# Six-layer causal linear-attention transformer with int8 final projection

A Trainium2 kernel in raw Bass, and a series of changes to it. Each change is traced through the code, then its result is given.

A first pass normalises 16 blocks of 512 tokens and stores each one in token layout (`x_tok`) and feature layout (`x_dim`). Each of six layers is then run as a software pipeline: step `u` computes the front of block `u + 1` (projections, features, key-value sums), the attention of block `u` and the back of block `u - 1` (output projection, feed-forward, layer norms). The tensor engine writes eight PSUM banks, `S` for scores and `PM` for everything else, while the scalar and vector engines drain them, the Pool engine post-processes results in SBUF and the sync engine loads the next layer's weights. Semaphores order all of it: `Clock.wait` turns a block index into an absolute count, and `take` makes the tensor engine wait for a bank's last reader before it writes there. A last pass quantises each block and multiplies it by the int8 weights.

## The inputs

The reference program's inputs, by name, type and shape:

~~~text
L0_attn_x: float32 [8, 1024, 128]
L0_attn_Wq: float32 [6, 128, 128]
L0_attn_bq: float32 [6, 128]
L0_attn_Wk: float32 [6, 128, 128]
L0_attn_bk: float32 [6, 128]
L0_attn_Wv: float32 [6, 128, 128]
L0_attn_bv: float32 [6, 128]
L0_attn_Wo: float32 [6, 128, 128]
L0_attn_bo: float32 [6, 128]
L0_attn_omega: float32 [6, 8, 8]
L0_attn_g1: float32 [6, 128]
L0_attn_be1: float32 [6, 128]
L0_attn_W1: float32 [6, 128, 512]
L0_attn_bf1: float32 [6, 512]
L0_attn_W2: float32 [6, 512, 128]
L0_attn_bf2: float32 [6, 128]
L0_attn_g2: float32 [6, 128]
L0_attn_be2: float32 [6, 128]
L0_ffn_weight_q: int8 [128, 128]
L0_ffn_weight_scale: float32 [128]
L0_ffn_bias: float32 [128]
~~~

## The kernel

This version passes the check below. Parts that the changes do not touch are left out, as marked.

~~~python
import concourse.bass as bass
from concourse import mybir
from contextlib import ExitStack
F32 = mybir.dt.float32
BF16 = mybir.dt.bfloat16
I8 = mybir.dt.int8
I32 = mybir.dt.int32
ALU = mybir.AluOpType
ACT = mybir.ActivationFunctionType
AX_X = mybir.AxisListType.X
P = 128
L = 6
H = 16
D = 8
M = 8
FE = 2 * M
NG = 2
CH = 4
T = CH * P
HC = P // 2
NH = 2 * CH
NB = 16
NPAIR = NB // 2
FF = 512
FB = FF // P
LN_EPS = 1e-5
ATT_EPS = 1e-6
Q_EPS = 1e-6
HEAD_SCALE = D ** -0.25
SQ_SCALE = (0.5 * D ** -0.5) ** 0.5
ROUND = 12582912.0
C_ID = 0
C_CAUSAL = C_ID + P
C_NORM = C_CAUSAL + HC
C_DEN = C_NORM + NG * P
C_STATE = C_DEN + NG * P
C_OM = C_STATE + P
C_EVEN = C_OM + NG * P
C_ODD = C_EVEN + 1
C_EPS = C_ODD + 1
C_POW = C_EPS + 4
C_ZERO = C_POW + 4
C_AEPS = C_ZERO + 1
C_ALL = C_AEPS + 1
V_BQ, V_BK, V_G1, V_BE1, V_G2, V_BE2, V_BF1 = 0, 1, 2, 3, 4, 5, 6
V_OM = V_BF1 + FB
NV = V_OM + M
R_BV, R_BO, R_G1, R_BE1, R_BF2, R_G2, R_BE2 = range(7)
NR = 7
W_Q, W_K, W_V, W_O, W_1, W_2 = 0, P, 2 * P, 3 * P, 4 * P, 4 * P + FF
W_ALL = 4 * P + 2 * FF
LOADS = 8
def build(nc, x, Wq, Wk, Wv, Wo, W1, W2, vectors, rows, wq_t, wscale, bias, const, out):
# ... lines 54 to 56 left out
    with ExitStack() as ctx:
        def sb(name, shape, dt=F32):
            return ctx.enter_context(nc.sbuf_tensor(name, shape, dt))
        def sem(name):
            return ctx.enter_context(nc.semaphore(name))
# ... lines 62 to 112 left out
        S = [ctx.enter_context(nc.psum_tensor(f"S{i}", [P, 512], F32)) for i in range(4)]
        PM = [ctx.enter_context(nc.psum_tensor(f"M{i}", [P, 512], F32)) for i in range(4)]
# ... lines 115 to 128 left out
        class Clock:
            def __init__(self, eng):
                self.eng, self.l, self.i = eng, None, None
            def wait(self, name, u, per, k):
                self.wait_pair(name, u, 2 * per, per * (u[1] % 2) + k)
            def wait_pair(self, name, u, per_pair, k):
                looped, c = u
                if not looped and c < 0:
                    return
                pair = self.l * NPAIR + c // 2 if not looped else self.l * NPAIR + self.i + c // 2
                if name in ("xdim_stored", "x_stored"):
                    pair = pair + NPAIR
                self.eng.wait_ge(s[name], pair * per_pair + k)
            def block(self, u):
                return self.i * 2 + u[1] if u[0] else u[1] % NB
            def incoming(self, u):
                return 0 if u[1] < 0 else self.l + 1
        def layers(eng, steps):
            ck = Clock(eng)
            def inner_steps():
                with eng.Fori(0, NPAIR - 1) as i:
                    ck.i = i
                    steps(ck, (True, 1), True, True, True)
                    steps(ck, (True, 2), True, True, True)
            eng.wait_ge(s["xdim_stored"], NB)
            eng.wait_ge(s["x_stored"], NB)
            ck.l = 0
            steps(ck, (False, -1), True, False, False, new_front=True, new_back=True)
            steps(ck, (False, 0), True, True, False)
            with eng.Fori(0, L - 1) as l:
                ck.l = l
                inner_steps()
                steps(ck, (False, NB - 1), True, True, True, new_front=True)
                steps(ck, (False, NB), True, True, True, new_back=True)
            ck.l = L - 1
            inner_steps()
            steps(ck, (False, NB - 1), False, True, True)
            steps(ck, (False, NB), False, False, True)
        def nxt(u, d):
            return (u[0], u[1] + d)
        def pairs(eng, body):
            body(0)
            with eng.Fori(1, NPAIR) as i:
                body(i)
        def wait_before(eng, name, value):
            if not (isinstance(value, int) and value == 0):
                eng.wait_ge(s[name], value)
        block = ctx.enter_context(nc.Block())
        @block.sync
        def _(sp):
            sp.dma_start(cst[:, :], const).then_inc(s["const_loaded"], 16)
            sp.dma_start(wi8[:, :], wq_t).then_inc(s["const_loaded"], 16)
            def load_x(b, p):
                sp.dma_start(xin[:, p, :].rearrange("p (n d) -> p n d", n=CH), x_v[b, :, :, :]).then_inc(s[f"x_loaded{p}"], 16)
            load_x(0, 0)
            load_x(1, 1)
            def load_layer(l):
                for dst, src in [
                    (w_next[:, W_Q:W_Q + P], Wq[l, :, :]), (w_next[:, W_K:W_K + P], Wk[l, :, :]),
                    (w_next[:, W_V:W_V + P], Wv[l, :, :]), (w_next[:, W_O:W_O + P], Wo[l, :, :]),
                    (w_next[:, W_1:W_1 + FF], W1[l, :, :]),
                    (w_next[:, W_2:W_2 + FF].rearrange("p (f n) -> p f n", f=FB), W2_v[l, :, :, :]),
                    (v_next[:, :], vectors[l, :, :]),
                    (r_next[:, :, :].rearrange("p a b -> p (a b)"), rows[l, :, :].to_broadcast([P, NR * P])),
                ]:
                    sp.dma_start(dst, src).then_inc(s["weights_loaded"], 16)
# ... lines 195 to 199 left out
            with sp.Fori(1, L) as l:
                sp.wait_ge(s["back_taken"], l * 3)
                load_layer(l)
            sp.wait_ge(s["xdim_stored"], (L + 1) * NB)
            sp.wait_ge(s["x_stored"], (L + 1) * NB)
            sp.dma_start(q_rows[:, 0, :], wscale.unsqueeze(0).to_broadcast([P, P])).then_inc(s["rows_loaded"], 16)
            sp.dma_start(q_rows[:, 1, :], bias.unsqueeze(0).to_broadcast([P, P])).then_inc(s["rows_loaded"], 16)
            def f_load(b, p):
                sp.dma_start(xin[:, p, :].rearrange("p (n d) -> p n d", n=CH), x_v[b, :, :, :]).then_inc(s[f"f_loaded{p}"], 16)
            def f_store(b, p):
                sp.dma_start(out_v[b, :, :, :], relu[:, 2 * p, :].rearrange("p (n d) -> p n d", n=CH)).then_inc(s[f"stored{p}"], 16)
# ... lines 211 to 213 left out
                for p in range(2):
                    sp.wait_ge(s["f_out"], i * 2 + p + 1)
                    f_store(i * 2 + p, p)
                    f_load(i * 2 + 2 + p, p)
            for b in (NB - 2, NB - 1):
                sp.wait_ge(s["f_out"], b + 1)
                f_store(b, b % 2)
            for p in range(2):
                sp.wait_ge(s[f"stored{p}"], 16 * NPAIR)
        @block.tensor
        def _(pe):
            mm = pe.matmul
            pe.wait_ge(s["const_loaded"], 32)
            def first_pass(i):
                for p in range(2):
                    pe.wait_ge(s["x_normed"], i * 2 + p + 1)
                    wait_before(pe, "xdim_stored", i * 2)
                    for n in range(CH):
                        last = pe.transpose(PM[p][:, n * P:(n + 1) * P], z_first[p][:, n * P:(n + 1) * P], ident)
                    last.then_inc(s["p0_transposed"], 1)
            pairs(pe, first_pass)
            def steps(ck, u, front, attend, back, new_front=False, new_back=False):
                f, b = nxt(u, 1), nxt(u, -1)
                before = nxt(u, -2)
                reader = {0: [("xdim_stored", before, 1, 1)], 1: [("xdim_stored", before, 1, 1)],
                          2: [("xdim_stored", before, 1, 1)], 3: [("att_stored", b, 4, 4)]}
                if attend:
                    reader[0].append(("kv_masked", u, 2, 2))
                    reader[1].append(("den_shifted", u, 1, 1))
                    reader[2].append(("kv_masked", u, 2, 1))
                def take(bank, *new):
                    for r in reader[bank]:
                        ck.wait(*r)
                    reader[bank] = [new]
                pf, pa, pb = f[1] % 2, u[1] % 2, b[1] % 2
                def scores(n):
                    if n == 0:
                        ck.wait("features_ready", u, 4, 4)
                        ck.wait("q_masked", u, 4, 4)
                    for r in range(4):
                        if n:
                            ck.wait("pw_ready", u, 16, 4 * (n - 1) + r + 1)
                        else:
                            ck.wait("pw_ready", b, 16, 12 + r + 1)
                    for g in range(NG):
                        for r in range(4):
                            rows = slice(32 * r, 32 * r + 32)
                            for h in range(2):
                                half = slice(n * P + HC * h, n * P + HC * (h + 1))
                                last = mm(S[r][HC * h:HC * (h + 1), g * P:(g + 1) * P].rearrange("p (v t) -> p v t", v=2),
                                          kf[rows, pa, g, half], qm[rows, pa, g, :, half], start=True, stop=True,
                                          tile_position=(32 * r, HC * h))
                            if g == NG - 1:
                                last.then_inc(s["scores_ready"], 1)
                def values(n, h):
                    if h == 0:
                        ck.wait("pw_ready", u, 16, 4 * n + 4)
                        if n == 0:
                            ck.wait("v_stored", u, 4, 4)
                            ck.wait_pair("state_ready", u, 2 * NH - 1, NH if pa == 0 else 2 * NH - 1)
                        take(3, "att_stored", u, 4, n + 1)
                    else:
                        ck.wait("half_attended", u, 4, n + 1)
                    keys = slice(HC * h, HC * (h + 1))
                    to = slice(n * P + HC * h, n * P + HC * (h + 1))
                    for t in range(4):
                        mm(PM[3][32 * t:32 * t + 32, to], state[:, pa, 2 * n + h, 32 * t:32 * t + 32],
                           qf[:, pa, t // 2, to], start=True, stop=False, tile_position=(0, 32 * t))
                    for si in range(4):
                        for t in range(4):
                            head = 4 * t + si
                            g, r, v = head // 8, head % 8 // 2, head % 2
                            last = mm(PM[3][32 * t:32 * t + 32, to], vbd[keys, pa, n, t, 32 * si:32 * si + 32],
                                      pw[keys, n % 2, r, g * P + v * HC:g * P + (v + 1) * HC],
                                      start=False, stop=(si == 3), tile_position=(HC * h, 32 * t))
                    last.then_inc(s[("half_attended", "attended")[h]], 1)
                if attend:
                    scores(0)
                if new_front:
                    m = ck.incoming(u)
                    pe.wait_ge(s["weights_loaded"], (m + 1) * (16 * LOADS))
                    for bank in (1, 2):
                        for r in reader[bank]:
                            ck.wait(*r)
                    for j in range(2):
                        last = pe.transpose(PM[1][:, j * P:(j + 1) * P], w_next[:, (W_Q, W_K)[j]:(W_Q, W_K)[j] + P], ident)
                    last.then_inc(s["wT_ready"], 1)
                if back:
                    pe.wait_ge(s["back_taken"], ck.l * 3 + 3)
                    ck.wait("att_stored", b, 4, 4)
                    take(0, "t1_added", b, 1, 1)
                    for n in range(CH):
                        last = mm(PM[0][:, n * P:(n + 1) * P], a_dim[:, n * P:(n + 1) * P],
                                  w_cur[:, W_O:W_O + P], start=True, stop=True)
                    last.then_inc(s["o_projected"], 1)
                if new_front:
                    pe.wait_ge(s["wT_stored"], m + 1)
                    pe.wait_ge(s["om_ready"], m + 1)
                    for j in range(2):
                        mm(PM[1][:, j * NG * P:(j + 1) * NG * P], wqk_T[:, j * P:(j + 1) * P], om_pm,
                           start=True, stop=True)
                    for g in range(NG):
                        last = mm(PM[2][:, 2 * g:2 * g + 2], om_pm[:, g * P:(g + 1) * P], v_next[:, V_BQ:V_BQ + 2],
                                  start=True, stop=True)
                    last.then_inc(s["fused_ready"], 1)
                    pe.wait_ge(s["setup_done"], m * 3 + 3)
                    pe.wait_ge(s["front_taken"], m * 2 + 2)
                    reader[1], reader[2] = [], []
                if front:
                    ck.wait("xc_ready", f, 1, 1)
                    for j in range(2):
                        take(1 + j, "squared", f, 2, j + 1)
                        mm(PM[1 + j][:, :], w_cur[:, (W_Q, W_K)[j]:(W_Q, W_K)[j] + P], xc[:, pf, :],
                           start=True, stop=True).then_inc(s["projected"], 1)
                if attend:
                    values(0, 0)
                    scores(1)
                    values(0, 1)
                def logits(j, banks):
                    for g in range(NG):
                        take(banks[g], "features_ready", f, 4, 2 * j + g + 1)
                        mm(PM[banks[g]][:, :], w_feat[:, j, g * P:(g + 1) * P], xc[:, pf, :], start=True, stop=False)
                        if g == 0:
                            ck.wait("squared", f, 2, j + 1)
                        mm(PM[banks[g]][:, :], cst[:, C_NORM + g * P:C_NORM + (g + 1) * P], sq[:, j, :],
                           start=False, stop=True).then_inc(s["logits_ready"], 1)
                if front:
                    logits(0, (1, 2))
                if attend:
                    values(1, 0)
                if back:
                    ck.wait("z1_ready", b, 4, 4)
                    take(0, "h1_dim_ready", b, 1, 1)
                    for n in range(CH):
                        last = pe.transpose(PM[0][:, n * P:(n + 1) * P], z[:, n * P:(n + 1) * P], ident)
                    last.then_inc(s["z1_transposed"], 1)
                if attend:
                    values(1, 1)
                def hidden(k, bank):
                    take(bank, "relu_ready", b, 4, k + 1)
                    if k == 0:
                        ck.wait("h1_dim_ready", b, 1, 1)
                    mm(PM[bank][:, :], w_cur[:, W_1 + k * P:W_1 + (k + 1) * P], h1_dim[:, :],
                       start=True, stop=True).then_inc(s["hidden_ready"], 1)
                if front:
                    logits(1, (1, 2))
                if back:
                    for k in range(3):
                        hidden(k, k)
                if attend:
                    scores(2)
                if back:
                    hidden(3, 0)
                if front:
                    take(1, "v_stored", f, 4, 4)
                    for n in range(CH):
                        last = mm(PM[1][:, n * P:(n + 1) * P], xc[:, pf, n * P:(n + 1) * P], w_cur[:, W_V:W_V + P],
                                  start=True, stop=True)
                    last.then_inc(s["v_projected"], 1)
                def transpose_keys(g, bank):
                    ck.wait("features_ready", f, 4, 3 + g)
                    take(bank, "ktok_stored", f, 2, g + 1)
                    for n in range(CH):
                        last = pe.transpose(PM[bank][:, n * P:(n + 1) * P], kf[:, pf, g, n * P:(n + 1) * P], ident)
                    last.then_inc(s["k_transposed"], 1)
                if front:
                    transpose_keys(0, 2)
                if attend:
                    values(2, 0)
                if front:
                    transpose_keys(1, 0)
                if attend:
                    values(2, 1)
                if back:
                    ck.wait("relu_ready", b, 4, 4)
                    take(1, "t2_added", b, 1, 1)
                    for n in range(CH):
                        for k in range(FB):
                            last = mm(PM[1][:, n * P:(n + 1) * P], relu[:, k, n * P:(n + 1) * P],
                                      w_cur[:, W_2 + k * P:W_2 + (k + 1) * P], start=(k == 0), stop=(k == FB - 1))
                    last.then_inc(s["ff_down"], 1)
                if attend:
                    scores(3)
                def denominators(g):
                    if g == 0:
                        ck.wait("qk_ready", f, 2, 2)
                        take(1, "den_shifted", f, 1, 1)
                    last = mm(PM[1][:, :], cst[:, C_DEN + g * P:C_DEN + (g + 1) * P], qk[:, g, :],
                              start=(g == 0), stop=(g == NG - 1))
                    if g == NG - 1:
                        last.then_inc(s["den_ready"], 1)
                def keys_values(h, bank):
                    if h == 0:
                        ck.wait("ktok_stored", f, 2, 2)
                        ck.wait("v_stored", f, 4, 4)
                    take(bank, "kv_masked", f, 2, h + 1)
                    keys = slice(HC * h, HC * (h + 1))
                    for n in range(CH):
                        for g in range(NG):
                            last = mm(PM[bank][:, n * P + 64 * g:n * P + 64 * g + 64].rearrange("p (t s d) -> p t s d", t=2, s=4),
                                      ktok[keys, pf, g, n * P:(n + 1) * P],
                                      vbd[keys, pf, n, 2 * g:2 * g + 2, :].rearrange("p t (s c) -> p t s c", c=40)[:, :, :, 0:D],
                                      start=True, stop=True, tile_position=(HC * h, 0))
                    last.then_inc(s["kv_ready"], 1)
                for h in range(2):
                    if front:
                        denominators(h)
                        keys_values(h, (2, 0)[h])
                    if attend:
                        values(3, h)
                if back:
                    ck.wait("z2_ready", b, 4, 4)
                    take(2, "xdim_stored", b, 1, 1)
                    for n in range(CH):
                        last = pe.transpose(PM[2][:, n * P:(n + 1) * P], z[:, n * P:(n + 1) * P], ident)
                    last.then_inc(s["z2_transposed"], 1)
            layers(pe, steps)
            pe.wait_ge(s["xdim_stored"], (L + 1) * NB)
            pe.wait_ge(s["wi_ready"], 1)
            def last_pass(i):
                pe.wait_ge(s["f_q"], i + 1)
                wait_before(pe, "f_qT", i)
                for n in range(CH):
                    last = pe.transpose(PM[0][:, n * P:(n + 1) * P], h1[:, n * P:(n + 1) * P], ident)
                last.then_inc(s["f_transposed"], 1)
                pe.wait_ge(s["f_qT"], i + 1)
                wait_before(pe, "f_acc", i * CH)
                for n in range(CH):
                    last = mm(PM[1][:, n * P:(n + 1) * P], qT[:, n * P:(n + 1) * P], wi[:, :], start=True, stop=True)
                last.then_inc(s["f_mm"], 1)
            last_pass(0)
            with pe.Fori(1, NB) as i:
                last_pass(i)
        @block.scalar
        def _(act):
            with act.Fori(0, NPAIR) as i:
                for p in range(2):
                    act.wait_ge(s["x_normed"], i * 2 + p + 1)
                    act.activation(x_tok[:, i * 2 + p, :], z_first[p][:, :], ACT.Copy).then_inc(s["x_stored"], 1)
                    act.wait_ge(s["p0_transposed"], i * 2 + p + 1)
                    act.activation(x_dim[:, i * 2 + p, :], PM[p][:, :], ACT.Copy).then_inc(s["xdim_stored"], 1)
            def steps(ck, u, front, attend, back, new_front=False, new_back=False):
                f, b = nxt(u, 1), nxt(u, -1)
                pf = f[1] % 2
                def features(j, banks, dst):
                    for g in range(NG):
                        ck.wait("logits_ready", f, 4, 2 * j + g + 1)
                        act.activation(dst[:, pf, g, :], PM[banks[g]][:, :], ACT.Exp, bias=b_feat[:, g, j:j + 1])\
                            .then_inc(s["features_ready"], 1)
                if new_front:
                    m = ck.incoming(u)
                    act.wait_ge(s["weights_loaded"], (m + 1) * (16 * LOADS))
                    ck.wait("v_projected", u, 1, 1)
                    act.activation(w_cur[:, W_Q:W_O], w_next[:, W_Q:W_O], ACT.Copy).then_inc(s["front_taken"], 1)
                    ck.wait("v_stored", u, 4, 4)
                    act.activation(r_cur[:, R_BV, :], r_next[:, R_BV, :], ACT.Copy).then_inc(s["front_taken"], 1)
                    ck.wait("den_ready", u, 1, 1)
                    act.wait_ge(s["wT_ready"], m + 1)
                    act.activation(wqk_T, PM[1][:, 0:2 * P], ACT.Copy).then_inc(s["wT_stored"], 1)
                    act.activation(b_sq[:, :], v_next[:, V_BQ:V_BQ + 2], ACT.Copy, scale=SQ_SCALE).then_inc(s["setup_done"], 1)
                    act.wait_ge(s["fused_ready"], m + 1)
                    act.activation(w_feat[:, :, :].rearrange("p a b -> p (a b)"), PM[1][:, :], ACT.Copy).then_inc(s["setup_done"], 1)
                    act.activation(b_feat[:, :, :].rearrange("p a b -> p (a b)"), PM[2][:, 0:2 * NG], ACT.Copy)\
                        .then_inc(s["setup_done"], 1)
                    act.wait_ge(s["setup_done"], m * 3 + 3)
                if front:
                    ck.wait("v_projected", nxt(f, -2), 1, 1)
                    act.activation(xc[:, pf, :], x_dim[:, ck.block(f), :], ACT.Copy).then_inc(s["xc_ready"], 1)
                    ck.wait_pair("state_ready", u, 2 * NH - 1, NH if u[1] % 2 == 0 else 2 * NH - 1)
                    for j in range(2):
                        ck.wait("projected", f, 2, j + 1)
                        act.activation(sq[:, j, :], PM[1 + j][:, :], ACT.Square, bias=b_sq[:, j:j + 1], scale=SQ_SCALE)\
                            .then_inc(s["squared"], 1)
                    features(0, (1, 2), qf)
                if back:
                    ck.wait("z1_transposed", b, 1, 1)
                    act.activation(h1_dim[:, :], PM[0][:, :], ACT.Identity, bias=v_cur[:, V_BE1:V_BE1 + 1],
                                   scale=v_cur[:, V_G1:V_G1 + 1]).then_inc(s["h1_dim_ready"], 1)
                if front:
                    features(1, (1, 2), kf)
                if back:
                    for k, bank in enumerate((0, 1, 2, 0)):
                        ck.wait("hidden_ready", b, 4, k + 1)
                        act.activation(relu[:, k, :], PM[bank][:, :], ACT.Relu, bias=v_cur[:, V_BF1 + k:V_BF1 + k + 1])\
                            .then_inc(s["relu_ready"], 1)
                if front:
                    for g, bank in enumerate((2, 0)):
                        ck.wait("k_transposed", f, 2, g + 1)
                        act.activation(ktok[:, pf, g, :], PM[bank][:, :], ACT.Copy).then_inc(s["ktok_stored"], 1)
                if new_back:
                    m = ck.incoming(u)
                    ck.wait("ff_down", b, 1, 1)
                    act.activation(w_cur[:, W_O:W_ALL], w_next[:, W_O:W_ALL], ACT.Copy).then_inc(s["back_taken"], 1)
                if front:
                    ck.wait("rden_ready", u, 4, 4)
                    ck.wait("den_ready", f, 1, 1)
                    act.activation(den[:, :], PM[1][:, :], ACT.Identity, bias=cst[:, C_AEPS:C_AEPS + 1])\
                        .then_inc(s["den_shifted"], 1)
                if back:
                    ck.wait("z2_transposed", b, 1, 1)
                    act.activation(x_dim[:, ck.block(b), :], PM[2][:, :], ACT.Identity, bias=v_cur[:, V_BE2:V_BE2 + 1],
                                   scale=v_cur[:, V_G2:V_G2 + 1]).then_inc(s["xdim_stored"], 1)
                if new_back:
                    ck.wait("xdim_stored", b, 1, 1)
                    act.activation(v_cur[:, :], v_next[:, :], ACT.Copy).then_inc(s["back_taken"], 1)
                    ck.wait("x_stored", b, 1, 1)
                    act.activation(r_cur[:, R_BO:NR, :].rearrange("p a b -> p (a b)"),
                                   r_next[:, R_BO:NR, :].rearrange("p a b -> p (a b)"), ACT.Copy).then_inc(s["back_taken"], 1)
                    act.wait_ge(s["back_taken"], m * 3 + 3)
            layers(act, steps)
            def last_pass(i):
                act.wait_ge(s["f_transposed"], i + 1)
                wait_before(act, "f_mm", i)
                act.activation(qT, PM[0][:, :], ACT.Copy).then_inc(s["f_qT"], 1)
            last_pass(0)
            with act.Fori(1, NB) as i:
                last_pass(i)
        @block.vector
        def _(dve):
            v = nc.vector
            v.memset(vbd[:, :, :, :, :].rearrange("p a b c d -> p (a b c d)"), 0.0).then_inc(s["zeros_set"], 1)
            v.memset(state[:, 0, 0, :], 0.0).then_inc(s["zeros_set"], 1)
            dve.wait_ge(s["const_loaded"], 32)
            v.tensor_copy(wi[:, :], wi8[:, :].bitcast(I8)).then_inc(s["wi_ready"], 1)
            def norm_stats(src, half, cnt, s_stats, s_mv):
                for n in range(CH):
                    v.bn_stats(stats[:, n, :], src[:, n * P:(n + 1) * P]).then_inc(s[s_stats], 1)
                cnt(s_stats, CH)
                v.memset(spare[:, :], 0.0)
                for n in range(CH):
                    v.bn_aggr(mv[:, half, n, :], stats[:, n, :]).then_inc(s[s_mv], 1)
            def normalise(dst, src, half, s_z):
                for n in range(CH):
                    v.tensor_scalar(dst[:, n * P:(n + 1) * P], src[:, n * P:(n + 1) * P], mv[:, half, n, 0:1],
                                    rstd[:, half, n:n + 1], ALU.subtract, ALU.mult).then_inc(s[s_z], 1)
            def first_pass(i):
                for p in range(2):
                    dve.wait_ge(s[f"x_loaded{p}"], i * 16 + 16)
                    norm_stats(xin[:, p, :], p, lambda name, k: dve.wait_ge(s[name], i * 8 + 4 * p + k), "p0_stats", "p0_mv")
                    dve.wait_ge(s["p0_rstd"], i * 2 + p + 1)
                    wait_before(dve, "p0_transposed", i * 2)
                    wait_before(dve, "x_stored", i * 2)
                    for n in range(CH):
                        last = v.tensor_scalar(z_first[p][:, n * P:(n + 1) * P], xin[:, p, n * P:(n + 1) * P],
                                               mv[:, p, n, 0:1], rstd[:, p, n:n + 1], ALU.subtract, ALU.mult)
                    last.then_inc(s["x_normed"], 1)
            pairs(dve, first_pass)
            def steps(ck, u, front, attend, back, new_front=False, new_back=False):
                f, b = nxt(u, 1), nxt(u, -1)
                pf, pa, pb = f[1] % 2, u[1] % 2, b[1] % 2
                causal = cst[:, C_CAUSAL:C_CAUSAL + HC].unsqueeze(1).to_broadcast([P, 4, HC])
                def wait_states(w):
                    ck.wait_pair("state_ready", w, 2 * NH - 1, NH if w[1] % 2 == 0 else 2 * NH - 1)
                def mask_scores(n):
                    ck.wait("attended", u if n >= 2 else b, 4, n - 1 if n >= 2 else n + 3)
                    for r in range(4):
                        ck.wait("scores_ready", u, 16, 4 * n + r + 1)
                        v.tensor_tensor(pw[:, n % 2, r, :].rearrange("p (a t) -> p a t", a=4),
                                        S[r][:, 0:4 * HC].rearrange("p (a t) -> p a t", a=4), causal, ALU.mult)\
                            .then_inc(s["pw_ready"], 1)
                def attention_out(n):
                    ck.wait("attended", u, 4, n + 1)
                    ck.wait("rden_ready", u, 4, n + 1)
                    v.tensor_tensor(a_dim[:, n * P:(n + 1) * P], PM[3][:, n * P:(n + 1) * P], rden[:, n * P:(n + 1) * P],
                                    ALU.mult).then_inc(s["att_stored"], 1)
                def invert(n):
                    if n == 0:
                        ck.wait("den_shifted", u, 1, 1)
                    v.reciprocal(rden[:, n * P:(n + 1) * P], den[:, n * P:(n + 1) * P]).then_inc(s["rden_ready"], 1)
                if new_front:
                    m = ck.incoming(u)
                    dve.wait_ge(s["weights_loaded"], (m + 1) * (16 * LOADS))
                    ck.wait("den_ready", u, 1, 1)
                    v.tensor_tensor(om_pm.rearrange("p (a m) -> p a m", m=M),
                                    cst[:, C_OM:C_OM + NG * P].rearrange("p (a m) -> p a m", m=M),
                                    v_next[:, V_OM:V_OM + M].unsqueeze(1).to_broadcast([P, 2 * H, M]), ALU.mult)\
                        .then_inc(s["om_ready"], 1)
                if attend:
                    mask_scores(0)
                if back:
                    dve.wait_ge(s["back_taken"], ck.l * 3 + 3)
                    ck.wait("o_projected", b, 1, 1)
                    v.tensor_tensor(t1[:, :], PM[0][:, :], x_tok[:, ck.block(b), :], ALU.add).then_inc(s["t1_added"], 1)
                    ck.wait("t1_added", b, 1, 1)
                    v.tensor_tensor(t1[:, :].rearrange("p (n d) -> p n d", n=CH), t1[:, :].rearrange("p (n d) -> p n d", n=CH),
# ... lines 599 to 608 left out
                if attend:
                    invert(1)
                    attention_out(1)
                if front:
                    for g in range(NG):
                        ck.wait("features_ready", f, 4, g + 1)
                        for e in range(2):
                            v.tensor_scalar(qm[:, pf, g, e, :], qf[:, pf, g, :], cst[:, C_EVEN + e:C_EVEN + e + 1], None,
                                            ALU.mult).then_inc(s["q_masked"], 1)
                if attend:
# ... lines 619 to 650 left out
                for h in range(2):
                    if front:
                        ck.wait("kv_ready", f, 2, h + 1)
                        wait_states(u)
                        v.tensor_tensor(kv[:, h, :].rearrange("p (n c) -> p n c", n=CH),
                                        PM[(2, 0)[h]][:, :].rearrange("p (n c) -> p n c", n=CH),
                                        cst[:, C_STATE:C_STATE + P].unsqueeze(1).to_broadcast([P, CH, P]), ALU.mult)\
                            .then_inc(s["kv_masked"], 1)
                    if h == 0 and back:
                        ck.wait("rstd2", b, 1, 1)
                        normalise(z, t2, 1, "z2_ready")
                if front:
                    for j in range(NH - pf):
                        ck.wait("kv_masked", f, 2, j % 2 + 1)
                        term = kv[:, j % 2, (j // 2) * P:(j // 2 + 1) * P]
                        if pf == 0 and j == NH - 1:
# ... lines 667 to 671 left out
                        else:
                            if j:
                                ck.wait_pair("state_ready", f, 2 * NH - 1, NH * pf + j)
                            v.tensor_tensor(dst, state[:, pf, j, :], term, ALU.add).then_inc(s["state_ready"], 1)
                if attend:
                    attention_out(3)
            layers(dve, steps)
            dve.wait_ge(s["xdim_stored"], (L + 1) * NB)
            dve.wait_ge(s["x_stored"], (L + 1) * NB)
            dve.wait_ge(s["rows_loaded"], 32)
            def last_pass(i):
                for p in range(2):
# ... lines 684 to 692 left out
                    v.tensor_reduce(amax[:, 0, :], z[:, :].rearrange("p (n d) -> p n d", n=CH), AX_X, ALU.max,
                                    apply_absolute_value=True).then_inc(s["f_amax"], 1)
                    dve.wait_ge(s["f_amax"], k + 1)
                    v.tensor_scalar(amax[:, 1, :], amax[:, 0, :], Q_EPS, 1.0 / 127.0, ALU.max, ALU.mult).then_inc(s["f_scale"], 1)
# ... lines 697 to 715 left out
        def _(pool):
# ... lines 717 to 719 left out
            def inv_std(half, signal_add, signal, wait_added):
                g.tensor_tensor(vep[:, half, :], mv[:, half, :, 1], eps4, ALU.add).then_inc(s[signal_add], 1)
                wait_added()
                g.tensor_tensor(rstd[:, half, :], vep[:, half, :], pow4, ALU.pow).then_inc(s[signal], 1)
            with pool.Fori(0, NPAIR) as i:
                for p in range(2):
                    pool.wait_ge(s["p0_mv"], i * 8 + 4 * p + 4)
                    inv_std(p, "p0_vep", "p0_rstd", lambda: pool.wait_ge(s["p0_vep"], i * 2 + p + 1))
            def steps(ck, u, front, attend, back, new_front=False, new_back=False):
                f, b = nxt(u, 1), nxt(u, -1)
                rows = [P, CH, P]
                def affine(dst, mid, scale_row, shift_row, s_mid, s_dst):
                    g.tensor_tensor(mid[:, :].rearrange("p (n d) -> p n d", n=CH), z[:, :].rearrange("p (n d) -> p n d", n=CH),
                                    r_cur[:, scale_row, :].unsqueeze(1).to_broadcast(rows), ALU.mult).then_inc(s[s_mid], 1)
                    ck.wait(s_mid, b, 1, 1)
                    return g.tensor_tensor(dst.rearrange("p (n d) -> p n d", n=CH), mid[:, :].rearrange("p (n d) -> p n d", n=CH),
                                           r_cur[:, shift_row, :].unsqueeze(1).to_broadcast(rows), ALU.add).then_inc(s[s_dst], 1)
# ... lines 737 to 749 left out
                if new_front:
                    pool.wait_ge(s["fused_ready"], ck.incoming(u) + 1)
                if front:
                    for gr in range(NG):
# ... lines 754 to 795 left out
def kernel(**inputs):
# ... lines 797 to 801 left out
    arrays["in_vectors"] = np.ascontiguousarray(np.concatenate(
        [given[n][:, :, None] for n in ["bq", "bk", "g1", "be1", "g2", "be2"]]
        + [given["bf1"].reshape(L, FB, P).transpose(0, 2, 1), np.tile(given["omega"], (1, H, 1))], axis=2))
# ... lines 805 to 811 left out
    args = [nc.dram_tensor(n, a.shape, mybir.dt.from_np(a.dtype), kind="ExternalInput").ap() for n, a in arrays.items()]
    out = nc.dram_tensor("result", arrays["in_x"].shape, F32, kind="ExternalOutput").ap()
# ... lines 814 to 817 left out
~~~

## The check

Each version is built for the chip and then run in the instruction-level simulator with its race detector on. The run must end, and the outputs must be finite and agree with the reference within bounds. A version can fail by a data race (a PSUM bank conflict among them), a semaphore race, a deadlock, NaN or inf, wrong values, a read of memory that it has not written, or a refusal by the build. The simulator fills memory that was never written with NaN and refuses most reads of bytes that still belong to an earlier tile.

## Change 1, to the kernel above

~~~diff
--- before.py
+++ after.py
@@ -332,7 +332,7 @@
                 def logits(j, banks):
                     for g in range(NG):
                         take(banks[g], "features_ready", f, 4, 2 * j + g + 1)
-                        mm(PM[banks[g]][:, :], w_feat[:, j, g * P:(g + 1) * P], xc[:, pf, :], start=True, stop=False)
+                        mm(PM[banks[g]][:, :], w_feat[:, j, g * P:(g + 1) * P], x_dim[:, ck.block(f), :], start=True, stop=False)
                         if g == 0:
                             ck.wait("squared", f, 2, j + 1)
                         mm(PM[banks[g]][:, :], cst[:, C_NORM + g * P:C_NORM + (g + 1) * P], sq[:, j, :],
~~~

In `logits`, the first matmul of each group takes its moving operand from `x_dim[:, ck.block(f), :]` instead of `xc[:, pf, :]`. Two things are to be checked: whether `x_dim` at `ck.block(f)` holds the same values as `xc[:, pf, :]`, in a dtype that matches `w_feat`, and whether the waits order these reads after the write of that `x_dim` block and before its next overwrite.

The old operand is filled by `act.activation(xc[:, pf, :], x_dim[:, ck.block(f), :], ACT.Copy)`, with no scale and no bias. `sb` allocates `F32` by default, and no printed line gives either tensor another dtype. The new operand therefore has the same values, and its pairing with `w_feat` is unchanged.

The layer-l input of block f is increment 16l + f + 1 of `xdim_stored`. In step u = f - 1 bank 1's list holds `("xdim_stored", before, 1, 1)` with before = f - 3, which is count 16l + f + 14. The tensor engine waits for it at its first use of bank 1, ahead of `logits(0, (1, 2))`. Steps -1 and 0, where negative indices are skipped, rest on `eng.wait_ge(s["xdim_stored"], NB)`.

The block is next overwritten in step f + 1, when b = f. Back in step f - 1 the scalar engine's `features` waits for all four `logits_ready` counts of f. Each is raised by the group's second matmul, and the Trainium skill's TensorE page states that matmuls complete in program order, so the changed reads are over before the overwrite.

Verdict: it passes the check.

Result: the version passed the check.

## Change 2, to the kernel above

~~~diff
--- before.py
+++ after.py
@@ -238,8 +238,8 @@
                 reader = {0: [("xdim_stored", before, 1, 1)], 1: [("xdim_stored", before, 1, 1)],
                           2: [("xdim_stored", before, 1, 1)], 3: [("att_stored", b, 4, 4)]}
                 if attend:
-                    reader[0].append(("kv_masked", u, 2, 2))
-                    reader[1].append(("den_shifted", u, 1, 1))
+                    reader[0] = [("kv_masked", u, 2, 2)]
+                    reader[1] = [("den_shifted", u, 1, 1)]
                     reader[2].append(("kv_masked", u, 2, 1))
                 def take(bank, *new):
                     for r in reader[bank]:
~~~

In steps with `attend`, the reader lists of banks 0 and 1 start with only the `kv_masked` or `den_shifted` entry, without the `xdim_stored` entry. Two things are to be checked: whether `kv_masked` and `den_shifted` for `u` cover the last readers of `PM[0]` and `PM[1]` from the preceding step, and whether every other ordering that the `xdim_stored` wait gave the tensor engine is supplied by another wait.

In step u - 1 the front block is u. The last write to `PM[0]` there is `keys_values` with h = 1, and its reader, the vector multiply into `kv[:, h, :]`, raises `kv_masked` to count 2 for u. The last write to `PM[1]` is `denominators`, read by `act.activation(den[:, :], PM[1][:, :], ...)`, which raises `den_shifted`. Earlier uses of both banks in that step were closed by later `take` calls or, for the `new_front` uses of `PM[1]`, by the explicit waits for `wT_stored` and `setup_done`. Every `attend` step follows a step whose front was u, so the two entries cover the last readers. Steps without `attend` keep their old lists.

The activation that raises `xdim_stored` reads `PM[2]` and `v_cur` and writes `x_dim`. The tensor engine reads neither of those SBUF tensors, and `reader[2].append(("kv_masked", u, 2, 1))` leaves bank 2's `xdim_stored` entry ahead of its first write. The work that can start sooner is the output projection into `PM[0]` and the first projection into `PM[1]`. Their operands are ordered by `att_stored`, `back_taken`, `xc_ready` and the earlier `front_taken` wait, so no ordering is lost.

Verdict: it passes the check.

Result: the version passed the check.

## Change 3, to the kernel above

~~~diff
--- before.py
+++ after.py
@@ -514,7 +514,6 @@
                     act.activation(x_dim[:, ck.block(b), :], PM[2][:, :], ACT.Identity, bias=v_cur[:, V_BE2:V_BE2 + 1],
                                    scale=v_cur[:, V_G2:V_G2 + 1]).then_inc(s["xdim_stored"], 1)
                 if new_back:
-                    ck.wait("xdim_stored", b, 1, 1)
                     act.activation(v_cur[:, :], v_next[:, :], ACT.Copy).then_inc(s["back_taken"], 1)
                     ck.wait("x_stored", b, 1, 1)
                     act.activation(r_cur[:, R_BO:NR, :].rearrange("p a b -> p (a b)"),
~~~

The scalar engine no longer waits on `xdim_stored` for block `b` before it copies `v_next` into `v_cur`. Two things are to be checked: whether the activation that writes `x_dim` has finished reading its scale and bias from `v_cur` before the copy overwrites them, and whether all other readers of the old `v_cur` are ordered before the copy by the waits that remain.

In layer 0's step `(False, NB)` both `back` and `new_back` are true, and b is block 15. The scalar engine waits for `z2_transposed`, then issues the activation into `x_dim[:, ck.block(b), :]` with `bias=v_cur[:, V_BE2:V_BE2 + 1]` and `scale=v_cur[:, V_G2:V_G2 + 1]`. The very next instruction is now `act.activation(v_cur[:, :], v_next[:, :], ACT.Copy)`, which overwrites those two columns. The `z2_transposed` wait stands before the read, and the `x_stored` wait stands after the overwrite. Only the deleted wait, for count 32, lay between them. The Trainium skill's ScalarE page says back-to-back ACTIVATEs overlap by about 93 ns, so queue order alone does not show that the earlier one has finished before the next starts, and the write races the read.

The other printed readers of `v_cur` are the `h1_dim` activation and the four `relu` activations. The tensor engine waits for `h1_dim_ready` before `hidden(0, 0)` and for all four `relu_ready` counts before the matmuls that raise `ff_down`. The scalar engine waits for `ff_down` at the top of its `new_back` code, so those reads are ordered. The scale and bias read of the final activation alone is left unprotected.

Verdict: it fails with a data race.

Result: the version failed with a data race.

~~~text
RaceCondition: Single-core race (core 0)
WRITE(v_cur) without proper synchronization with prior op READ(v_cur) which is Activation instruction #324, but this WRITE is only synchronized with Activation instructions through #321.
Prior Instruction I-4144 : ACT Activation wait:S[z2_transposed]>=R[Activation_tmp_3991] out=[dt.float32@x_dim_set+7680:[[8192, 128], [1, 512]]] in=[dt.float32@M2_set:[[512, 128], [1, 512]], dt.float32@v_cur_set+5:[[18, 128], [1, 1]], dt.float32@v_cur_set+4:[[18, 128], [1, 1]], 0] func=ActivationFunctionType.Identity  update:S[xdim_stored]++1
Current Instruction I-4145 : ACT Activation out=[dt.float32@v_cur_set:[[18, 128], [1, 18]]] in=[dt.float32@v_next_set:[[18, 128], [1, 18]], 0, 1, 0] func=ActivationFunctionType.Copy  update:S[back_taken]++1
~~~
